# A change to a kernel

A Trainium2 kernel in raw Bass. Each change is traced through the code before it is run; then its result is given, and at the end why.

## The kernel

This version passes the check below.

~~~python
import concourse.bass as bass
from concourse import mybir
from concourse.alu_op_type import AluOpType
from contextlib import ExitStack
fp32 = mybir.dt.float32
i32 = mybir.dt.int32
ACT = mybir.ActivationFunctionType
BATCH, D, FIELDS = 512, 128, 26
NV = FIELDS + 1
TB = 128
TILES = BATCH // TB
N1, N2 = 512, 256
C1, C2 = N1 // 128, N2 // 128
QUADS, Q = 4, 32
SLOTS = NV - 1
ZC = -(-SLOTS // QUADS)
GRP = 4
GROUPS = -(-NV // GRP)
VPAD = 32
def members(g):
    return range(g * GRP, min((g + 1) * GRP, NV))
def pair_row(i):
    return D + i * (NV - 1) - i * (i - 1) // 2
def chunk_rows(c):
    return Q * min(QUADS, SLOTS - QUADS * c)
def dlrm_tower(nc, dense, ids, tables, w1, b1, w2, b2, w3, out):
    with ExitStack() as ctx:
        def sb(name, shape, dt=fp32):
            return ctx.enter_context(nc.sbuf_tensor(name, shape, dt))
        def pb(name, shape):
            return ctx.enter_context(nc.psum_tensor(name, shape, fp32))
        def sem(name):
            return ctx.enter_context(nc.semaphore(name))
        idx = sb("idx", [TB, TILES, FIELDS], i32)
        rows = sb("rows", [TB, NV, D])
        vecT = sb("vecT", [D, TB, VPAD])
        pairs = sb("pairs", [128, ZC, TB])
        ident = sb("ident", [128, 128])
        w1d = sb("w1d", [D, N1])
        w1e = sb("w1e", [D, N1])
        w1z = sb("w1z", [128, ZC, N1])
        w2s = sb("w2s", [128, C1, N2])
        w3s = sb("w3s", [128, C2])
        b1s = sb("b1s", [128, C1])
        b2s = sb("b2s", [128, C2])
        h1 = sb("h1", [128, C1, TB])
        h2 = sb("h2", [128, C2, TB])
        y = sb("y", [1, BATCH])
        turned = [pb(f"turned{k}", [128, GRP, TB]) for k in range(2)]
        gram = pb("gram", [128, TB // QUADS, Q])
        h1p = pb("h1p", [128, C1, TB])
        h2p = pb("h2p", [128, C2, TB])
        yp = pb("yp", [1, TB])
        ids_in = sem("ids_in")
        dense_in = sem("dense_in")
        w1z_in = sem("w1z_in")
        w1d_in = sem("w1d_in")
        small_in = sem("small_in")
        gathered = [sem(f"gathered{g}") for g in range(GROUPS)]
        ident_zero = sem("ident_zero")
        ident_ready = sem("ident_ready")
        w1z_zero = sem("w1z_zero")
        pairs_zero = sem("pairs_zero")
        w1d_ready = sem("w1d_ready")
        turn_done = sem("turn_done")
        vec_dve = sem("vec_dve")
        vec_act = sem("vec_act")
        gram_done = sem("gram_done")
        pairs_dve = sem("pairs_dve")
        pairs_act = sem("pairs_act")
        h1_done = sem("h1_done")
        h1_ready = sem("h1_ready")
        h2_done = sem("h2_done")
        h2_ready = sem("h2_ready")
        y_done = sem("y_done")
        y_ready = sem("y_ready")
        stored = sem("stored")
        block = ctx.enter_context(nc.Block())
        EVEN = len(range(0, GROUPS, 2))
        ODD = GROUPS - EVEN
        @block.sync
        def _(sp):
            sp.dma_start(idx[:, :, :], ids.rearrange("(t p) f -> p t f", p=TB)).then_inc(ids_in, 16)
            sp.dma_start(rows[:, 0, :], dense[0:TB, :]).then_inc(dense_in, 16)
            sp.dma_start(w1d[:, :], w1[0:D, :]).then_inc(w1d_in, 16)
            sp.dma_start(w1e[:, :], w1[w1.shape[0] - D:, :]).then_inc(w1d_in, 16)
            sp.wait_ge(w1z_zero, 1)
            for i in range(SLOTS):
                p = Q * (i % QUADS)
                n = NV - 1 - i
                sp.dma_start(w1z[p + i + 1:p + NV, i // QUADS, :],
                             w1[pair_row(i):pair_row(i) + n, :]).then_inc(w1z_in, 16)
            sp.dma_start(w2s[:, :, :], w2.rearrange("(c p) n -> p c n", p=128)).then_inc(small_in, 16)
            sp.dma_start(w3s[:, :], w3).then_inc(small_in, 16)
            sp.dma_start(b1s[:, :], b1).then_inc(small_in, 16)
            sp.dma_start(b2s[:, :], b2).then_inc(small_in, 16)
            with sp.Fori(1, TILES) as t:
                sp.wait_ge(turn_done, t * GROUPS - (GROUPS - 1))
                sp.dma_start(rows[:, 0, :], dense[bass.ds(t * TB, TB), :]).then_inc(dense_in, 16)
            sp.wait_ge(y_ready, TILES)
            sp.dma_start(out, y[:, :]).then_inc(stored, 16)
            sp.wait_ge(stored, 16)
        @block.gpsimd
        def _(pool):
            nc.gpsimd.memset(ident[:, :], 0.0).then_inc(ident_zero, 1)
            pool.wait_ge(ident_zero, 1)
            nc.gpsimd.affine_select(out=ident[:, :], in_=ident[:, :], compare_op=AluOpType.not_equal, fill=1.0,
                                    base=0, pattern=[[-1, 128]], channel_multiplier=1).then_inc(ident_ready, 1)
            pool.wait_ge(ids_in, 16)
            for t in range(TILES):
                for g in range(GROUPS):
                    if t > 0:
                        pool.wait_ge(turn_done, (t - 1) * GROUPS + g + 1)
                    for v in members(g):
                        if v == 0:
                            continue
                        pool.indirect_dma_start(rows[:, v, :], None, tables[v - 1][:, :],
                                                bass.IndirectOffsetOnAxis(ap=idx[:, t, v - 1:v], axis=0)
                                                ).then_inc(gathered[g], 16)
        @block.tensor
        def _(pe):
            def wait_bank(t, g, peeled):
                done, k = (vec_dve, EVEN) if g % 2 == 0 else (vec_act, ODD)
                n = t * k + g // 2
                if not (peeled and g < 2):
                    pe.wait_ge(done, n)
            def turn_tile(t, peeled=False):
                for g in range(GROUPS):
                    n = len([v for v in members(g) if v > 0])
                    pe.wait_ge(gathered[g], t * (16 * n) + 16 * n)
                    if g == 0:
                        pe.wait_ge(dense_in, t * 16 + 16)
                    wait_bank(t, g, peeled)
                    for v in members(g):
                        last = nc.tensor.transpose(turned[g % 2][:, v - g * GRP, :], rows[:, v, :], ident[:, :])
                    last.then_inc(turn_done, 1)
            def gram_tile(t, peeled=False):
                pe.wait_ge(vec_dve, t * EVEN + EVEN)
                pe.wait_ge(vec_act, t * ODD + ODD)
                for k in range(TB // QUADS):
                    for q in range(QUADS):
                        v = vecT[:, q * Q + k, :]
                        last = nc.tensor.matmul(gram[q * Q:q * Q + NV, k, 0:SLOTS], v[:, 0:NV], v[:, 0:SLOTS],
                                                start=True, stop=True)
                last.then_inc(gram_done, 1)
            def mlp_tile(t, peeled=False):
                for n in range(C1):
                    ns = slice(n * 128, (n + 1) * 128)
                    if n == 0 and peeled:
                        pe.wait_ge(w1d_ready, 1)
                    nc.tensor.matmul(h1p[:, n, :], w1d[:, ns], vecT[:, :, 0], start=True, stop=False)
                    if n == 0:
                        pe.wait_ge(pairs_dve, t + 1)
                        pe.wait_ge(pairs_act, t + 1)
                        if peeled:
                            pe.wait_ge(w1z_in, 16 * SLOTS)
                    for c in range(ZC):
                        k = chunk_rows(c)
                        last = nc.tensor.matmul(h1p[:, n, :], w1z[0:k, c, ns], pairs[0:k, c, :],
                                                start=False, stop=(c == ZC - 1))
                last.then_inc(h1_done, 1)
            def mlp2_tile(t, peeled=False):
                pe.wait_ge(h1_ready, t + 1)
                for m in range(C2):
                    for n in range(C1):
                        last = nc.tensor.matmul(h2p[:, m, :], w2s[:, n, m * 128:(m + 1) * 128], h1[:, n, :],
                                                start=(n == 0), stop=(n == C1 - 1))
                last.then_inc(h2_done, 1)
                pe.wait_ge(h2_ready, t + 1)
                for m in range(C2):
                    last = nc.tensor.matmul(yp[:, :], w3s[:, m:m + 1], h2[:, m, :],
                                            start=(m == 0), stop=(m == C2 - 1))
                last.then_inc(y_done, 1)
            pe.wait_ge(ident_ready, 1)
            turn_tile(0, True)
            gram_tile(0)
            mlp_tile(0, True)
            pe.wait_ge(small_in, 64)
            mlp2_tile(0)
            with pe.Fori(1, TILES) as t:
                turn_tile(t)
                gram_tile(t)
                mlp_tile(t)
                mlp2_tile(t)
        def pairs_copy(copy, s):
            for jm in range(QUADS):
                n = len(range(jm, SLOTS, QUADS))
                last = copy(pairs[jm * Q:jm * Q + NV, 0:n, s * Q:(s + 1) * Q],
                            gram[s * Q:s * Q + NV, :, jm:jm + (n - 1) * QUADS + 1:QUADS].rearrange("p k c -> p c k"))
            return last
        def vec_copy(copy, g):
            n = len(members(g))
            return copy(vecT[:, :, g * GRP:g * GRP + n].rearrange("p b v -> p v b"), turned[g % 2][:, 0:n, :])
        @block.vector
        def _(dve):
            nc.vector.memset(w1z[:, :, :], 0.0).then_inc(w1z_zero, 1)
            nc.vector.memset(pairs[:, :, :], 0.0).then_inc(pairs_zero, 1)
            dve.wait_ge(w1d_in, 32)
            nc.vector.tensor_tensor(w1d[:, :], w1d[:, :], w1e[:, :], AluOpType.add).then_inc(w1d_ready, 1)
            dve.wait_ge(pairs_zero, 1)
            def tile(t, peeled=False):
                for g in range(0, GROUPS, 2):
                    dve.wait_ge(turn_done, t * GROUPS + g + 1)
                    vec_copy(nc.vector.tensor_copy, g).then_inc(vec_dve, 1)
                dve.wait_ge(gram_done, t + 1)
                pairs_copy(nc.vector.tensor_copy, 0)
                pairs_copy(nc.vector.tensor_copy, 1).then_inc(pairs_dve, 1)
                dve.wait_ge(h2_done, t + 1)
                for m in range(C2):
                    last = nc.vector.tensor_scalar(h2[:, m, :], h2p[:, m, :], b2s[:, m:m + 1], 0.0,
                                                   AluOpType.add, AluOpType.max)
                last.then_inc(h2_ready, 1)
                dve.wait_ge(y_done, t + 1)
                nc.vector.tensor_copy(y[:, bass.ds(t * TB, TB)], yp[:, :]).then_inc(y_ready, 1)
            tile(0)
            with dve.Fori(1, TILES) as t:
                tile(t)
        @block.scalar
        def _(act):
            act.wait_ge(pairs_zero, 1)
            def tile(t, peeled=False):
                for g in range(1, GROUPS, 2):
                    act.wait_ge(turn_done, t * GROUPS + g + 1)
                    vec_copy(nc.scalar.copy, g).then_inc(vec_act, 1)
                act.wait_ge(gram_done, t + 1)
                pairs_copy(nc.scalar.copy, 2)
                pairs_copy(nc.scalar.copy, 3).then_inc(pairs_act, 1)
                act.wait_ge(h1_done, t + 1)
                for n in range(C1):
                    last = nc.scalar.activation(h1[:, n, :], h1p[:, n, :], ACT.Relu, bias=b1s[:, n:n + 1])
                last.then_inc(h1_ready, 1)
            act.wait_ge(small_in, 64)
            tile(0)
            with act.Fori(1, TILES) as t:
                tile(t)
INPUTS = (["r_dense_features", "ids"] + [f"tbl_{f}" for f in range(FIELDS)]
          + ["W_top1", "b_top1", "W_top2", "b_top2", "W_top3"])
def kernel(**inputs):
    import numpy as np
    import concourse.bacc as bacc
    from concourse import mybir
    from concourse.bass_utils import run_bass_kernel_spmd as run
    nc = bacc.Bacc("TRN2", target_bir_lowering=False, num_devices=1)
    arrays, ap = {}, {}
    for name in INPUTS:
        a = np.asarray(inputs[name])
        if name in ("b_top1", "b_top2", "W_top3"):
            a = a.reshape(-1, 128).T
        a = np.ascontiguousarray(a)
        arrays["in_" + name] = a
        ap[name] = nc.dram_tensor("in_" + name, a.shape, mybir.dt.from_np(a.dtype), kind="ExternalInput").ap()
    out = nc.dram_tensor("out_y", (1, BATCH), mybir.dt.float32, kind="ExternalOutput").ap()
    dlrm_tower(nc, ap["r_dense_features"], ap["ids"], [ap[f"tbl_{f}"] for f in range(FIELDS)],
               ap["W_top1"], ap["b_top1"], ap["W_top2"], ap["b_top2"], ap["W_top3"], out)
    r = run(nc, [arrays], core_ids=[0])
    return r.results[0]["out_y"].reshape(BATCH, 1)
~~~

## The check

Each version is built for the chip and then run in the instruction-level simulator with its race detector on. The run must end, and the outputs must be finite and agree with the reference within bounds. A version can fail by a data race, a semaphore race, a deadlock, NaN or inf, wrong values, a read of memory that it has not written, or a refusal by the build. The simulator fills memory that was never written with NaN and refuses most reads of bytes that still belong to an earlier tile.

## Change 1, to the kernel above

~~~diff
--- before.py
+++ after.py
@@ -3,6 +3,7 @@
 from concourse.alu_op_type import AluOpType
 from contextlib import ExitStack
 fp32 = mybir.dt.float32
+fp32r = mybir.dt.float32r
 i32 = mybir.dt.int32
 ACT = mybir.ActivationFunctionType
 BATCH, D, FIELDS = 512, 128, 26
@@ -15,15 +16,36 @@
 SLOTS = NV - 1
 ZC = -(-SLOTS // QUADS)
 GRP = 4
-GROUPS = -(-NV // GRP)
 VPAD = 32
-def members(g):
-    return range(g * GRP, min((g + 1) * GRP, NV))
+SHARE = 125
+PICKED = [6, 7, 8, 11, 12, 13, 14]
+EARLY = 2
+BATCH_K = 8
+GRAMS = TB // QUADS // BATCH_K
+def runs(vectors):
+    out = []
+    for v in vectors:
+        if out and out[-1][-1] == v - 1 and len(out[-1]) < GRP:
+            out[-1].append(v)
+        else:
+            out.append([v])
+    return out
+GROUPS = runs([v for v in range(1, NV) if v - 1 not in PICKED])
+NG = len(GROUPS)
+EVEN, ODD = len(GROUPS[0::2]), len(GROUPS[1::2])
+WHOLE = [0] + [f + 1 for f in PICKED]
+WHOLE_RUNS = runs(WHOLE)
 def pair_row(i):
     return D + i * (NV - 1) - i * (i - 1) // 2
 def chunk_rows(c):
     return Q * min(QUADS, SLOTS - QUADS * c)
-def dlrm_tower(nc, dense, ids, tables, w1, b1, w2, b2, w3, out):
+def dlrm_tower(nc, dense, ids, ids_by_field, tables, w1, b1, w2, b2, w3, out):
+    LOTS = {f: tables[f].shape[0] // SHARE for f in PICKED}
+    MOST = max(LOTS.values())
+    for f in PICKED:
+        assert LOTS[f] * SHARE == tables[f].shape[0]
+    NP = len(PICKED)
+    FIRST = [sum(LOTS[f] for f in PICKED[:m]) for m in range(NP)]
     with ExitStack() as ctx:
         def sb(name, shape, dt=fp32):
             return ctx.enter_context(nc.sbuf_tensor(name, shape, dt))
@@ -32,6 +54,14 @@
         def sem(name):
             return ctx.enter_context(nc.semaphore(name))
         idx = sb("idx", [TB, TILES, FIELDS], i32)
+        idb = sb("idb", [128, 2, BATCH], i32)
+        rowid = sb("rowid", [128, 2, MOST])
+        raw = sb("raw", [SHARE, 2, MOST, D])
+        hi = sb("hi", [SHARE, 2, MOST, D], fp32r)
+        lo = sb("lo", [SHARE, 2, MOST, D], fp32r)
+        onehot = sb("onehot", [SHARE, 2, MOST, BATCH], fp32r)
+        whole = sb("whole", [D, 1 + NP, BATCH])
+        drows = sb("drows", [TB, TILES, D])
         rows = sb("rows", [TB, NV, D])
         vecT = sb("vecT", [D, TB, VPAD])
         pairs = sb("pairs", [128, ZC, TB])
@@ -47,24 +77,35 @@
         h2 = sb("h2", [128, C2, TB])
         y = sb("y", [1, BATCH])
         turned = [pb(f"turned{k}", [128, GRP, TB]) for k in range(2)]
-        gram = pb("gram", [128, TB // QUADS, Q])
+        gram = [pb(f"gram{k}", [128, BATCH_K, 128]) for k in range(2)]
         h1p = pb("h1p", [128, C1, TB])
         h2p = pb("h2p", [128, C2, TB])
-        yp = pb("yp", [1, TB])
+        yp = h2p[0:1, 0, :]
+        picked_acc = [gram[k][:, 0:GRP, :].rearrange("p a b -> p (a b)") for k in range(2)]
         ids_in = sem("ids_in")
+        idb_in = [sem(f"idb_in{k}") for k in range(2)]
+        table_in = [sem(f"table_in{k}") for k in range(2)]
         dense_in = sem("dense_in")
         w1z_in = sem("w1z_in")
         w1d_in = sem("w1d_in")
         small_in = sem("small_in")
-        gathered = [sem(f"gathered{g}") for g in range(GROUPS)]
+        gathered = [sem(f"gathered{g}") for g in range(NG)]
         ident_zero = sem("ident_zero")
         ident_ready = sem("ident_ready")
+        rowid_ready = sem("rowid_ready")
         w1z_zero = sem("w1z_zero")
-        pairs_zero = sem("pairs_zero")
+        pads_zero = sem("pads_zero")
         w1d_ready = sem("w1d_ready")
+        hi_ready = sem("hi_ready")
+        lo_ready = sem("lo_ready")
+        onehot_ready = sem("onehot_ready")
+        picked = sem("picked")
+        whole_ready = sem("whole_ready")
+        dense_turned = sem("dense_turned")
         turn_done = sem("turn_done")
         vec_dve = sem("vec_dve")
         vec_act = sem("vec_act")
+        spread = sem("spread")
         gram_done = sem("gram_done")
         pairs_dve = sem("pairs_dve")
         pairs_act = sem("pairs_act")
@@ -76,163 +117,262 @@
         y_ready = sem("y_ready")
         stored = sem("stored")
         block = ctx.enter_context(nc.Block())
-        EVEN = len(range(0, GROUPS, 2))
-        ODD = GROUPS - EVEN
         @block.sync
         def _(sp):
             sp.dma_start(idx[:, :, :], ids.rearrange("(t p) f -> p t f", p=TB)).then_inc(ids_in, 16)
-            sp.dma_start(rows[:, 0, :], dense[0:TB, :]).then_inc(dense_in, 16)
+            def load_table(m):
+                f, k = PICKED[m], m % 2
+                if m >= 2:
+                    sp.wait_ge(lo_ready, m - 1)
+                    sp.wait_ge(onehot_ready, FIRST[m - 1])
+                src = tables[f].rearrange("(p c) d -> p c d", c=LOTS[f])
+                whole_shares = SHARE - SHARE % 15
+                for a, b in ((0, whole_shares), (whole_shares, SHARE)):
+                    sp.dma_start(raw[a:b, k, 0:LOTS[f], :], src[a:b, :, :]).then_inc(table_in[k], 16)
+                sp.dma_start(idb[:, k, :], ids_by_field[f:f + 1, :].to_broadcast([128, BATCH])).then_inc(idb_in[k], 16)
+            def load_w1z(i):
+                p, n = Q * (i % QUADS), NV - 1 - i
+                sp.dma_start(w1z[p + i + 1:p + NV, i // QUADS, :],
+                             w1[pair_row(i):pair_row(i) + n, :]).then_inc(w1z_in, 16)
+            load_table(0)
+            load_table(1)
+            sp.dma_start(drows[:, :, :], dense.rearrange("(t p) d -> p t d", p=TB)).then_inc(dense_in, 16)
             sp.dma_start(w1d[:, :], w1[0:D, :]).then_inc(w1d_in, 16)
             sp.dma_start(w1e[:, :], w1[w1.shape[0] - D:, :]).then_inc(w1d_in, 16)
-            sp.wait_ge(w1z_zero, 1)
-            for i in range(SLOTS):
-                p = Q * (i % QUADS)
-                n = NV - 1 - i
-                sp.dma_start(w1z[p + i + 1:p + NV, i // QUADS, :],
-                             w1[pair_row(i):pair_row(i) + n, :]).then_inc(w1z_in, 16)
-            sp.dma_start(w2s[:, :, :], w2.rearrange("(c p) n -> p c n", p=128)).then_inc(small_in, 16)
-            sp.dma_start(w3s[:, :], w3).then_inc(small_in, 16)
             sp.dma_start(b1s[:, :], b1).then_inc(small_in, 16)
             sp.dma_start(b2s[:, :], b2).then_inc(small_in, 16)
-            with sp.Fori(1, TILES) as t:
-                sp.wait_ge(turn_done, t * GROUPS - (GROUPS - 1))
-                sp.dma_start(rows[:, 0, :], dense[bass.ds(t * TB, TB), :]).then_inc(dense_in, 16)
+            sp.dma_start(w3s[:, :], w3).then_inc(small_in, 16)
+            sp.dma_start(w2s[:, :, :], w2.rearrange("(c p) n -> p c n", p=128)).then_inc(small_in, 16)
+            sp.wait_ge(w1z_zero, 1)
+            per = -(-SLOTS // (NP - 2))
+            for m in range(2, NP):
+                load_table(m)
+                for i in range((m - 2) * per, min((m - 1) * per, SLOTS)):
+                    load_w1z(i)
             sp.wait_ge(y_ready, TILES)
             sp.dma_start(out, y[:, :]).then_inc(stored, 16)
             sp.wait_ge(stored, 16)
         @block.gpsimd
         def _(pool):
+            for k, f in enumerate((PICKED[0], PICKED[1])):
+                c = sorted(set(LOTS.values()))[k] if k < len(set(LOTS.values())) else MOST
+                nc.gpsimd.iota(rowid[:, k, 0:c], pattern=[[1, c]], base=0, channel_multiplier=c,
+                               allow_small_or_imprecise_dtypes=True).then_inc(rowid_ready, 1)
             nc.gpsimd.memset(ident[:, :], 0.0).then_inc(ident_zero, 1)
             pool.wait_ge(ident_zero, 1)
             nc.gpsimd.affine_select(out=ident[:, :], in_=ident[:, :], compare_op=AluOpType.not_equal, fill=1.0,
                                     base=0, pattern=[[-1, 128]], channel_multiplier=1).then_inc(ident_ready, 1)
             pool.wait_ge(ids_in, 16)
             for t in range(TILES):
-                for g in range(GROUPS):
+                for g, group in enumerate(GROUPS):
                     if t > 0:
-                        pool.wait_ge(turn_done, (t - 1) * GROUPS + g + 1)
-                    for v in members(g):
-                        if v == 0:
-                            continue
+                        pool.wait_ge(turn_done, (t - 1) * NG + g + 1)
+                    for v in group:
                         pool.indirect_dma_start(rows[:, v, :], None, tables[v - 1][:, :],
                                                 bass.IndirectOffsetOnAxis(ap=idx[:, t, v - 1:v], axis=0)
                                                 ).then_inc(gathered[g], 16)
         @block.tensor
         def _(pe):
-            def wait_bank(t, g, peeled):
-                done, k = (vec_dve, EVEN) if g % 2 == 0 else (vec_act, ODD)
-                n = t * k + g // 2
-                if not (peeled and g < 2):
-                    pe.wait_ge(done, n)
-            def turn_tile(t, peeled=False):
-                for g in range(GROUPS):
-                    n = len([v for v in members(g) if v > 0])
-                    pe.wait_ge(gathered[g], t * (16 * n) + 16 * n)
-                    if g == 0:
-                        pe.wait_ge(dense_in, t * 16 + 16)
-                    wait_bank(t, g, peeled)
-                    for v in members(g):
-                        last = nc.tensor.transpose(turned[g % 2][:, v - g * GRP, :], rows[:, v, :], ident[:, :])
-                    last.then_inc(turn_done, 1)
-            def gram_tile(t, peeled=False):
+            def pick(m):
+                f, k = PICKED[m], m % 2
+                pe.wait_ge(hi_ready, m + 1)
+                pe.wait_ge(lo_ready, m + 1)
+                if m >= 2:
+                    pe.wait_ge(whole_ready, m)
+                for c in range(LOTS[f]):
+                    pe.wait_ge(onehot_ready, FIRST[m] + c + 1)
+                    nc.tensor.matmul(picked_acc[k], hi[:, k, c, :], onehot[:, k, c, :], start=(c == 0), stop=False)
+                    last = nc.tensor.matmul(picked_acc[k], lo[:, k, c, :], onehot[:, k, c, :],
+                                            start=False, stop=(c == LOTS[f] - 1))
+                last.then_inc(picked, 1)
+            def turn(t, g, free=True):
+                group = GROUPS[g]
+                pe.wait_ge(gathered[g], t * (16 * len(group)) + 16 * len(group))
+                if free:
+                    if g % 2 == 0:
+                        pe.wait_ge(vec_dve, t * EVEN + g // 2)
+                    else:
+                        pe.wait_ge(vec_act, t * ODD + g // 2)
+                for n, v in enumerate(group):
+                    last = nc.tensor.transpose(turned[g % 2][:, n, :], rows[:, v, :], ident[:, :])
+                last.then_inc(turn_done, 1)
+            def products(t):
                 pe.wait_ge(vec_dve, t * EVEN + EVEN)
                 pe.wait_ge(vec_act, t * ODD + ODD)
-                for k in range(TB // QUADS):
-                    for q in range(QUADS):
-                        v = vecT[:, q * Q + k, :]
-                        last = nc.tensor.matmul(gram[q * Q:q * Q + NV, k, 0:SLOTS], v[:, 0:NV], v[:, 0:SLOTS],
+                pe.wait_ge(spread, t + 1)
+                for n in range(GRAMS):
+                    if n >= 2:
+                        pe.wait_ge(pairs_dve, t * GRAMS + n - 1)
+                        pe.wait_ge(pairs_act, t * GRAMS + n - 1)
+                    for k in range(BATCH_K):
+                        four = vecT[:, n * BATCH_K + k::Q, :]
+                        last = nc.tensor.matmul(gram[n % 2][:, k, 0:QUADS * SLOTS], four, four[:, :, 0:SLOTS],
                                                 start=True, stop=True)
-                last.then_inc(gram_done, 1)
-            def mlp_tile(t, peeled=False):
+                    last.then_inc(gram_done, 1)
+            def layers(t):
                 for n in range(C1):
                     ns = slice(n * 128, (n + 1) * 128)
-                    if n == 0 and peeled:
-                        pe.wait_ge(w1d_ready, 1)
-                    nc.tensor.matmul(h1p[:, n, :], w1d[:, ns], vecT[:, :, 0], start=True, stop=False)
+                    nc.tensor.matmul(h1p[:, n, :], w1d[:, ns], whole[:, 0, bass.ds(t * TB, TB)], start=True, stop=False)
                     if n == 0:
-                        pe.wait_ge(pairs_dve, t + 1)
-                        pe.wait_ge(pairs_act, t + 1)
-                        if peeled:
-                            pe.wait_ge(w1z_in, 16 * SLOTS)
+                        pe.wait_ge(pairs_dve, t * GRAMS + GRAMS)
+                        pe.wait_ge(pairs_act, t * GRAMS + GRAMS)
                     for c in range(ZC):
                         k = chunk_rows(c)
                         last = nc.tensor.matmul(h1p[:, n, :], w1z[0:k, c, ns], pairs[0:k, c, :],
                                                 start=False, stop=(c == ZC - 1))
-                last.then_inc(h1_done, 1)
-            def mlp2_tile(t, peeled=False):
-                pe.wait_ge(h1_ready, t + 1)
+                    last.then_inc(h1_done, 1)
                 for m in range(C2):
                     for n in range(C1):
+                        if m == 0:
+                            pe.wait_ge(h1_ready, t * C1 + n + 1)
                         last = nc.tensor.matmul(h2p[:, m, :], w2s[:, n, m * 128:(m + 1) * 128], h1[:, n, :],
                                                 start=(n == 0), stop=(n == C1 - 1))
                 last.then_inc(h2_done, 1)
                 pe.wait_ge(h2_ready, t + 1)
                 for m in range(C2):
-                    last = nc.tensor.matmul(yp[:, :], w3s[:, m:m + 1], h2[:, m, :],
-                                            start=(m == 0), stop=(m == C2 - 1))
+                    last = nc.tensor.matmul(yp, w3s[:, m:m + 1], h2[:, m, :], start=(m == 0), stop=(m == C2 - 1))
                 last.then_inc(y_done, 1)
             pe.wait_ge(ident_ready, 1)
-            turn_tile(0, True)
-            gram_tile(0)
-            mlp_tile(0, True)
+            pe.wait_ge(dense_in, 16)
+            for t in range(TILES):
+                last = nc.tensor.transpose(turned[1][:, t, :], drows[:, t, :], ident[:, :])
+            last.then_inc(dense_turned, 1)
+            for m in range(NP):
+                pick(m)
+                if 1 <= m <= NG:
+                    if m == 2:
+                        pe.wait_ge(whole_ready, 1)
+                    turn(0, m - 1, free=(m > 2))
+            for g in range(NP - 1, NG):
+                turn(0, g)
+            pe.wait_ge(whole_ready, 1 + NP)
+            pe.wait_ge(w1d_ready, 1)
+            pe.wait_ge(w1z_in, 16 * SLOTS)
             pe.wait_ge(small_in, 64)
-            mlp2_tile(0)
-            with pe.Fori(1, TILES) as t:
-                turn_tile(t)
-                gram_tile(t)
-                mlp_tile(t)
-                mlp2_tile(t)
-        def pairs_copy(copy, s):
+            with pe.Fori(0, TILES - 1) as t:
+                products(t)
+                for g in range(EARLY):
+                    turn(t + 1, g)
+                layers(t)
+                for g in range(EARLY, NG):
+                    turn(t + 1, g)
+            products(TILES - 1)
+            layers(TILES - 1)
+        def pairs_copy(copy, s, n):
             for jm in range(QUADS):
-                n = len(range(jm, SLOTS, QUADS))
-                last = copy(pairs[jm * Q:jm * Q + NV, 0:n, s * Q:(s + 1) * Q],
-                            gram[s * Q:s * Q + NV, :, jm:jm + (n - 1) * QUADS + 1:QUADS].rearrange("p k c -> p c k"))
+                slots = len(range(jm, SLOTS, QUADS))
+                a = s * SLOTS + jm
+                last = copy(pairs[jm * Q:jm * Q + NV, 0:slots, s * Q + n * BATCH_K:s * Q + (n + 1) * BATCH_K],
+                            gram[n % 2][s * Q:s * Q + NV, :, a:a + (slots - 1) * QUADS + 1:QUADS]
+                            .rearrange("p k c -> p c k"))
             return last
         def vec_copy(copy, g):
-            n = len(members(g))
-            return copy(vecT[:, :, g * GRP:g * GRP + n].rearrange("p b v -> p v b"), turned[g % 2][:, 0:n, :])
+            v, n = GROUPS[g][0], len(GROUPS[g])
+            return copy(vecT[:, :, v:v + n].rearrange("p b v -> p v b"), turned[g % 2][:, 0:n, :])
         @block.vector
         def _(dve):
-            nc.vector.memset(w1z[:, :, :], 0.0).then_inc(w1z_zero, 1)
-            nc.vector.memset(pairs[:, :, :], 0.0).then_inc(pairs_zero, 1)
-            dve.wait_ge(w1d_in, 32)
-            nc.vector.tensor_tensor(w1d[:, :], w1d[:, :], w1e[:, :], AluOpType.add).then_inc(w1d_ready, 1)
-            dve.wait_ge(pairs_zero, 1)
-            def tile(t, peeled=False):
-                for g in range(0, GROUPS, 2):
-                    dve.wait_ge(turn_done, t * GROUPS + g + 1)
+            def split_and_mark(m):
+                f, k = PICKED[m], m % 2
+                dve.wait_ge(hi_ready, m + 1)
+                if m >= 2:
+                    dve.wait_ge(picked, m - 1)
+                nc.vector.tensor_tensor(lo[:, k, 0:LOTS[f], :], raw[:, k, 0:LOTS[f], :],
+                                        hi[:, k, 0:LOTS[f], :].bitcast(fp32), AluOpType.subtract).then_inc(lo_ready, 1)
+                dve.wait_ge(idb_in[k], 16 * (m // 2 + 1))
+                kind = sorted(set(LOTS.values())).index(LOTS[f])
+                for c in range(LOTS[f]):
+                    nc.vector.tensor_scalar(onehot[:, k, c, :], idb[0:SHARE, k, :], rowid[0:SHARE, kind, c:c + 1],
+                                            None, AluOpType.is_equal).then_inc(onehot_ready, 1)
+            def group_copies(t, groups):
+                for g in groups:
+                    dve.wait_ge(turn_done, t * NG + g + 1)
                     vec_copy(nc.vector.tensor_copy, g).then_inc(vec_dve, 1)
-                dve.wait_ge(gram_done, t + 1)
-                pairs_copy(nc.vector.tensor_copy, 0)
-                pairs_copy(nc.vector.tensor_copy, 1).then_inc(pairs_dve, 1)
+            def pair_copies(t):
+                for n in range(GRAMS):
+                    dve.wait_ge(gram_done, t * GRAMS + n + 1)
+                    pairs_copy(nc.vector.tensor_copy, 0, n)
+                    pairs_copy(nc.vector.tensor_copy, 1, n).then_inc(pairs_dve, 1)
+            def ends(t):
                 dve.wait_ge(h2_done, t + 1)
                 for m in range(C2):
                     last = nc.vector.tensor_scalar(h2[:, m, :], h2p[:, m, :], b2s[:, m:m + 1], 0.0,
                                                    AluOpType.add, AluOpType.max)
                 last.then_inc(h2_ready, 1)
                 dve.wait_ge(y_done, t + 1)
-                nc.vector.tensor_copy(y[:, bass.ds(t * TB, TB)], yp[:, :]).then_inc(y_ready, 1)
-            tile(0)
-            with dve.Fori(1, TILES) as t:
-                tile(t)
+                nc.vector.tensor_copy(y[:, bass.ds(t * TB, TB)], yp).then_inc(y_ready, 1)
+            nc.vector.memset(vecT[:, :, NV:VPAD], 0.0)
+            nc.vector.memset(pairs[:, :, :], 0.0).then_inc(pads_zero, 1)
+            dve.wait_ge(rowid_ready, 2)
+            split_and_mark(0)
+            nc.vector.memset(w1z[:, :, :], 0.0).then_inc(w1z_zero, 1)
+            for m in range(1, NP):
+                split_and_mark(m)
+                if m >= 2 and m % 2 == 0 and m - 2 < NG:
+                    group_copies(0, [m - 2])
+            group_copies(0, [g for g in range(0, NG, 2) if g > NP - 3])
+            dve.wait_ge(w1d_in, 32)
+            nc.vector.tensor_tensor(w1d[:, :], w1d[:, :], w1e[:, :], AluOpType.add).then_inc(w1d_ready, 1)
+            with dve.Fori(0, TILES - 1) as t:
+                pair_copies(t)
+                group_copies(t + 1, range(0, EARLY, 2))
+                ends(t)
+                group_copies(t + 1, range(EARLY + EARLY % 2, NG, 2))
+            pair_copies(TILES - 1)
+            ends(TILES - 1)
         @block.scalar
         def _(act):
-            act.wait_ge(pairs_zero, 1)
-            def tile(t, peeled=False):
-                for g in range(1, GROUPS, 2):
-                    act.wait_ge(turn_done, t * GROUPS + g + 1)
+            def upper(m):
+                f, k = PICKED[m], m % 2
+                act.wait_ge(table_in[k], 32 * (m // 2 + 1))
+                if m >= 2:
+                    act.wait_ge(picked, m - 1)
+                nc.scalar.copy(hi[:, k, 0:LOTS[f], :], raw[:, k, 0:LOTS[f], :]).then_inc(hi_ready, 1)
+            def keep(m):
+                act.wait_ge(picked, m + 1)
+                nc.scalar.copy(whole[:, 1 + m, :], picked_acc[m % 2]).then_inc(whole_ready, 1)
+            def spread_whole(t):
+                at = 0
+                for run in WHOLE_RUNS:
+                    last = nc.scalar.copy(vecT[:, :, run[0]:run[-1] + 1].rearrange("p b v -> p v b"),
+                                          whole[:, at:at + len(run), bass.ds(t * TB, TB)])
+                    at += len(run)
+                last.then_inc(spread, 1)
+            def group_copies(t, groups):
+                for g in groups:
+                    act.wait_ge(turn_done, t * NG + g + 1)
                     vec_copy(nc.scalar.copy, g).then_inc(vec_act, 1)
-                act.wait_ge(gram_done, t + 1)
-                pairs_copy(nc.scalar.copy, 2)
-                pairs_copy(nc.scalar.copy, 3).then_inc(pairs_act, 1)
-                act.wait_ge(h1_done, t + 1)
+            def pair_copies(t):
+                for n in range(GRAMS):
+                    act.wait_ge(gram_done, t * GRAMS + n + 1)
+                    pairs_copy(nc.scalar.copy, 2, n)
+                    pairs_copy(nc.scalar.copy, 3, n).then_inc(pairs_act, 1)
+            def hidden(t):
                 for n in range(C1):
-                    last = nc.scalar.activation(h1[:, n, :], h1p[:, n, :], ACT.Relu, bias=b1s[:, n:n + 1])
-                last.then_inc(h1_ready, 1)
+                    act.wait_ge(h1_done, t * C1 + n + 1)
+                    nc.scalar.activation(h1[:, n, :], h1p[:, n, :], ACT.Relu, bias=b1s[:, n:n + 1]).then_inc(h1_ready, 1)
+            upper(0)
+            act.wait_ge(dense_turned, 1)
+            nc.scalar.copy(whole[:, 0, :], turned[1][:, :, :].rearrange("p a b -> p (a b)")).then_inc(whole_ready, 1)
+            upper(1)
+            for m in range(NP):
+                keep(m)
+                if m + 2 < NP:
+                    upper(m + 2)
+                if m >= 2 and m % 2 == 0 and m - 1 < NG:
+                    group_copies(0, [m - 1])
+            group_copies(0, [g for g in range(1, NG, 2) if g > NP - 2])
+            act.wait_ge(whole_ready, 1 + NP)
+            act.wait_ge(pads_zero, 1)
             act.wait_ge(small_in, 64)
-            tile(0)
-            with act.Fori(1, TILES) as t:
-                tile(t)
+            spread_whole(0)
+            with act.Fori(0, TILES - 1) as t:
+                pair_copies(t)
+                spread_whole(t + 1)
+                group_copies(t + 1, range(1, EARLY, 2))
+                hidden(t)
+                group_copies(t + 1, range(EARLY + 1 - EARLY % 2, NG, 2))
+            pair_copies(TILES - 1)
+            hidden(TILES - 1)
 INPUTS = (["r_dense_features", "ids"] + [f"tbl_{f}" for f in range(FIELDS)]
           + ["W_top1", "b_top1", "W_top2", "b_top2", "W_top3"])
 def kernel(**inputs):
@@ -249,8 +389,10 @@
         a = np.ascontiguousarray(a)
         arrays["in_" + name] = a
         ap[name] = nc.dram_tensor("in_" + name, a.shape, mybir.dt.from_np(a.dtype), kind="ExternalInput").ap()
+    arrays["in_ids_by_field"] = np.ascontiguousarray(arrays["in_ids"].T)
+    ids_by_field = nc.dram_tensor("in_ids_by_field", (FIELDS, BATCH), mybir.dt.int32, kind="ExternalInput").ap()
     out = nc.dram_tensor("out_y", (1, BATCH), mybir.dt.float32, kind="ExternalOutput").ap()
-    dlrm_tower(nc, ap["r_dense_features"], ap["ids"], [ap[f"tbl_{f}"] for f in range(FIELDS)],
+    dlrm_tower(nc, ap["r_dense_features"], ap["ids"], ids_by_field, [ap[f"tbl_{f}"] for f in range(FIELDS)],
                ap["W_top1"], ap["b_top1"], ap["W_top2"], ap["b_top2"], ap["W_top3"], out)
     r = run(nc, [arrays], core_ids=[0])
     return r.results[0]["out_y"].reshape(BATCH, 1)
~~~

### Trace

1. The diff in order.
   - Header: adds `fp32r`, `PICKED`, `EARLY`, `BATCH_K`, `runs`, the list `GROUPS`, and `WHOLE_RUNS`.
   - SBUF: adds `idb`, `rowid`, `raw`, `hi`, `lo`, `onehot`, `whole`, `drows`.
   - PSUM: `gram` becomes two tensors [128, 8, 128], `yp` becomes a slice of `h2p`, and `picked_acc` aliases the gram tensors.
   - Semaphores: about a dozen new ones; `pads_zero` replaces `pairs_zero`.
   - Sync: table loads on two slots, with `w1z` loads interleaved.
   - Pool: adds iotas; the gather loop runs over the new groups.
   - TensorE: adds `pick`, `turn`, `products`, `layers`. In `layers`, `h1_done` moves inside the `n` loop.
   - VectorE: adds split and one-hot. ScalarE: adds `upper`, `keep`, `spread_whole`, and per-`n` waits in `hidden`.
   - Host: adds the transposed ids.

2. Groups. The picked vectors are 7, 8, 9, 12, 13, 14, 15. The remaining runs are [1-4], [5,6], [10,11], [16-19], [20-23], [24-26], so NG=6, EVEN=3, ODD=3. `WHOLE_RUNS` is [0], [7-9], [12-15], with `at` = 0, 1, 4, which matches `whole` slots 0, 1-3, 4-7. Every vector 0..26 is written once.

3. PSUM space. `turned` takes 2 banks, each `gram` is 4096 bytes or 2 banks (4 in all), `h1p` is 4*128*4 = 2048 bytes or 1 bank, and `h2p` lies within 1. The total is 8 banks, which fits. The highest gram output is 4*26 = 104 columns at a 128 stride, so none crosses a bank. `picked_acc` is 512 fp32, exactly the first bank.

4. SBUF space. The terms that do not depend on `MOST` are about 85 KB, and each lot adds 7176 bytes. Table sizes are not printed, so the total cannot be formed. Nor can the assertion on `SHARE` or the number of distinct lot counts be decided. `raw` as `(p c)` and iota p*c+j agree.

5. Can a table slot be overwritten too early? `load_table(2)` waits `lo_ready` 1 and `onehot_ready` FIRST[1], so table 0's split and every one-hot are finished. The split itself waited for `hi_ready` 1, so `upper(0)` has read `raw`. For m=6 the values are 5 and FIRST[5], the same relation. The `table_in[k]` waits are 32, 64, 96, 128, and each next pair is issued only after the former was consumed. `idb_in` behaves likewise. No mixed count arises.

6. Can `hi`, `lo` or `onehot` change while TensorE reads them? `upper(m)` and `split_and_mark(m)` wait `picked` m-1, which is `pick(m-2)` finished. That matmul waited for `lo_ready`, so VectorE's own read of `hi` is also over. `pick(m)` waits `whole_ready` m: the dense copy contributes 1 and `keep(m-2)` brings it to m. The accumulator is free.

7. Does the prologue deadlock? TensorE m=1 turns group 0. At m=2 it turns group 1, after dense has been read from `turned[1]`. At m=3 it needs `vec_dve` 1, given after split 2. At m=4 it needs `vec_act` 1, given after `keep(2)`, `upper(4)` and turn 2. At m=5 it needs `vec_dve` 2, after split 4 and turn 3. At m=6 it needs `vec_act` 2, after `upper(6)` and turn 4. VectorE copies 0, 2, 4 and ScalarE copies 1, 3, 5. Table 2 waits `w1z_zero`, given after split 0, which of the tables needs only table 0. No cycle. The `w1z` loads use per=6: 0-5, 6-11, 12-17, 18-23, 24-25, total 26.

8. The removed VectorE wait on `pairs_zero`: can `pairs_copy` meet the memset? VectorE waits `gram_done`, TensorE waited `spread`, and ScalarE waited `pads_zero` before the first spread. This chain orders the memset first, including the earlier `vecT` padding memset on VectorE's FIFO.

9. Gram values. `vecT[:, n*8+k::32, :]` gives 4 batch columns by 32 vectors, so the output partition is q*32+v and the column is q'*26+slot. The copy takes `s*SLOTS+jm`; for s=3, jm=1 the end is 79+24+1=104, inside the written range. Destination columns s*32+n*8..+8 match. VectorE reads quadrants 0-1 and ScalarE 2-3, which the Trainium skill's PSUM page states may be accessed at the same time. Batch n=2 waits both copies of n=0 (value t*4+1). Sound.

10. Steady loop, t=0. `spread_whole(1)` follows `gram_done` 4, so `products(0)` has finished reading `vecT`. VectorE copies group 0 early, then 2, 4; ScalarE copies group 1 early, then 3, 5. `turn(1,0)` waits `vec_dve` 3 and the last, `turn(3,5)`, waits `vec_act` 11. Counts close with no cycle.

11. Is the `yp` alias safe? TensorE writes it only after `h2_ready`, once VectorE has read `h2p`. The next tile's `h2p` write follows `pairs_dve` of t+1, issued behind the `y` copy on VectorE's FIFO. It closes.

12. `h1p` in `layers`. Each `n` ends with `last.then_inc(h1_done, 1)`. ScalarE runs `act.wait_ge(h1_done, t * C1 + n + 1)` and then the activation reading `h1p[:, n, :]`. For t=0, n=0: the value reaches 1 and ScalarE starts reading bytes 0-511 of the bank over partitions 0-127. TensorE has no wait before n=1; the `pairs` waits apply only at n==0. It writes bytes 512-1023 of the same bank on all four quadrants. Does anything hold it? The first `h1_ready` wait comes only in the `m` loop, after all four `n`. Nothing does.

13. Is that overlap a fault when the bytes differ? The Trainium skill's PSUM page states that TensorE writing and ScalarE reading one bank × quadrant collide even on disjoint columns, raising an error and returning wrong reads. The former code raised `h1_done` once, after n=3, which kept the two apart. The overlap repeats at n=1 and n=2 and on all four tiles. When ScalarE reads n=3, the bank is quiet.

14. Other same-bank pairs: `turned[0]` belongs to VectorE and `turned[1]` to ScalarE, each waited for before reuse. `keep(m)` reads the other gram tensor from `pick(m+1)`. `h2p` is read only after all of its matmuls. None adds a conflict.

15. Weighing: data flow, counts and indices close. The unprinted table sizes leave a small risk of a refusal. The one uncovered pair is TensorE's write of a later slice of `h1p` against ScalarE's read of `h1p[:, n, :]` in one 2 KiB bank, with no ordering and met in the first tile. The forecast is a PSUM bank conflict, reported as a data race.

Verdict before the run: it fails with a data race (chance of passing: 23 in 100).

### Result

The version was refused by the build.

~~~text
AssertionError: matmul: the stationary operand (lhsT) lowers to [[4096, 128], [1024, 4], [1, 32]], which must be a [K, M] pattern with exactly one free dimension (got 3 dims including the partition dim); slice or rearrange lhsT so its free dims merge (the compiler back end: "RHS AP can only have one free dimension")
  line 395, in kernel: dlrm_tower(nc, ap["r_dense_features"], ap["ids"], ids_by_field, [ap[f"tbl_{f}"] for f in range(FIELDS)],
  line 174, in dlrm_tower: @block.tensor
  line 253, in _: products(t)
  line 209, in products: last = nc.tensor.matmul(gram[n % 2][:, k, 0:QUADS * SLOTS], four, four[:, :, 0:SLOTS],
~~~

## Trying a fix

The build refuses the Gram `matmul` because `lhsT` has two free dimensions. The lowered pattern is 128 partitions, then 4 at step 1024, then 32 at step 1. The changed line `four = vecT[:, n * BATCH_K + k::Q, :]` takes every 32nd batch column, and a column holds `VPAD` = 32 values, so the step is 32*32 = 1024. The two dimensions would merge only at a step of 32. A repair must supply 128 contiguous values and send each product to its own batch. Taking batches 4j to 4j+3, with j = `n * BATCH_K + k`, leaves the layout of `vecT` alone. Quadrant s then holds batch 4j+s, so `pairs_copy` must write at step `QUADS`. The other stationary operands printed have one free dimension.

~~~diff
--- before.py
+++ after.py
@@ -206,6 +206,8 @@
                         pe.wait_ge(pairs_act, t * GRAMS + n - 1)
                     for k in range(BATCH_K):
-                        four = vecT[:, n * BATCH_K + k::Q, :]
-                        last = nc.tensor.matmul(gram[n % 2][:, k, 0:QUADS * SLOTS], four, four[:, :, 0:SLOTS],
+                        j = n * BATCH_K + k
+                        four = vecT[:, j * QUADS:(j + 1) * QUADS, :]
+                        last = nc.tensor.matmul(gram[n % 2][:, k, 0:QUADS * SLOTS],
+                                                four.rearrange("p b v -> p (b v)"), four[:, :, 0:SLOTS],
                                                 start=True, stop=True)
                     last.then_inc(gram_done, 1)
@@ -263,5 +265,6 @@
                 slots = len(range(jm, SLOTS, QUADS))
                 a = s * SLOTS + jm
-                last = copy(pairs[jm * Q:jm * Q + NV, 0:slots, s * Q + n * BATCH_K:s * Q + (n + 1) * BATCH_K],
+                last = copy(pairs[jm * Q:jm * Q + NV, 0:slots,
+                                  n * BATCH_K * QUADS + s:(n + 1) * BATCH_K * QUADS:QUADS],
                             gram[n % 2][s * Q:s * Q + NV, :, a:a + (slots - 1) * QUADS + 1:QUADS]
                             .rearrange("p k c -> p c k"))
~~~

The stationary operand becomes 128 values at step 1. Each copy writes eight columns, n*32+s+4k, and the sixteen pairs of n and s cover all 128 batches once, so `h1p` keeps its order. No semaphore or space total changes. VectorE and ScalarE now write interleaved but disjoint words of `pairs`. The VectorE and ScalarE blocks had not been built when the refusal came, and the overlap on the `h1p` bank from step 12 remains, so a hidden second fault is the main risk. Chance of passing: 72 in 100.

The patched version failed with a data race.

~~~text
PsumBankConflict: PSUM bank conflict (core 0): Activation READ(h1p) and the earlier PE WRITE(h1p) both use PSUM bank 6, partitions 0-31, and nothing orders them: the earlier instruction is PE instruction #198 and engine Activation is only synchronized with PE instructions through #189. Two engines may not access one 2048-byte PSUM bank within the same 32-partition quadrant at the same time, reads included and whether or not their bytes overlap (here partitions 0-127 on PE and 0-127 on Activation): the bank is one single-ported RAM per partition and the hardware does not arbitrate. On trn2 the NEFF runs to completion and NRT reports TRAINIUM_NC_ERROR_TYPE_PSUM_COLLISION (NRT_EXEC_COMPLETED_WITH_ERR, code 1004), a colliding read can return corrupted data and a colliding Activation or DVE write is mostly dropped; measured for every pairing of a PE write, an Activation read or write and a DVE read or write in one block, clean across quadrants and across banks. Order the two with a semaphore wait, or put them on different banks. (neuron-cc's scheduler fences such pairs, in a pass concours
~~~

### A second try, on top of the first

The first fault is gone: the build accepts the Gram operand, and the fault it hid, found in steps 12 and 13, now shows. The message is cut at its end. ScalarE's read of `h1p` in bank 6 is synchronized with TensorE only through #189, and the write is #198. In `layers` the increment of `h1_done` stands inside the `n` loop, so `hidden` reads slice n after n+1 increments while TensorE goes on to slice n+1. `h1p` takes 4*128*4 = 2048 bytes, one bank. A repair must hold every read until all four slices are written. All eight banks are taken, so the order must come from the semaphore: one increment per tile and a wait for `t + 1`. `h2_done` already follows all its matmuls.

~~~diff
--- before.py
+++ after.py
@@ -223,5 +223,5 @@
                         last = nc.tensor.matmul(h1p[:, n, :], w1z[0:k, c, ns], pairs[0:k, c, :],
                                                 start=False, stop=(c == ZC - 1))
-                    last.then_inc(h1_done, 1)
+                last.then_inc(h1_done, 1)
                 for m in range(C2):
                     for n in range(C1):
@@ -351,6 +351,6 @@
                     pairs_copy(nc.scalar.copy, 3, n).then_inc(pairs_act, 1)
             def hidden(t):
+                act.wait_ge(h1_done, t + 1)
                 for n in range(C1):
-                    act.wait_ge(h1_done, t * C1 + n + 1)
                     nc.scalar.activation(h1[:, n, :], h1p[:, n, :], ACT.Relu, bias=b1s[:, n:n + 1]).then_inc(h1_ready, 1)
             upper(0)
~~~

TensorE completes its matmuls in order, so the one increment after the last slice covers every write to `h1p`. ScalarE still raises `h1_ready` four times a tile, and TensorE waits for all four before its next tile's first write, so the reverse order holds as well. No cycle arises, since `layers` waits for nothing from `hidden` before that increment. What is left is a later fault beyond the first tile's hidden layer, such as the reuse of `h2p` or a value error from the new column order. Chance of passing: 87 in 100.

The patched version passed the check.

The pass covers both patches together; the patched version was not run on a chip. It cures both faults: `lhsT` has one free dimension, and no activation reads `h1p` before the tile's last write. Given up is the overlap of `hidden` with the later slices' matmuls. Try 2's "so the order must come from the semaphore" is too strong: slices could alias the `gram` banks after the `pairs` waits, as `picked_acc` does earlier. Its "must hold every read until all four slices are written" is too strong as well: within the one bank, TensorE could instead wait for the read of slice n before it writes slice n+1. Try 1's "must supply 128 contiguous values" is also too strong: the message asks for one free dimension, which 128 values at any one constant step give.

## Why change 1 failed

The rule that decides the case is the builder's: in a matmul with no `perf_mode`, as here, the free dimensions of the stationary operand have to merge into one. The earlier kernel kept it with `v[:, 0:NV]`, taken from one batch column. The second fault breaks the rule of the Trainium skill's PSUM page that two engines are kept apart by bank × quadrant. A single `h1_done` after the last slice kept that rule before the change.

On a chip. The build refuses this version, so no program exists and nothing reaches a chip.

The trace in hindsight. Step 9 went wrong. It read "`vecT[:, n*8+k::32, :]` gives 4 batch columns by 32 vectors", checked output partitions and columns, and closed with "Sound". It never wrote down the operand's steps or asked whether the operand could be loaded as 128 stationary columns.

Steps 12 and 13 found the second fault. The build stopped before it could show, and the run of the first try then reported it. The patched version raises `h1_done` once per tile and passes.

Step 15 called the `h1p` pair "the one uncovered pair" and ranked this run-time fault first, although a refusal by the build comes before any run. It limited the risk of a refusal to table sizes. The counts in steps 5 and 10 recount correctly.

To carry over. When a change batches several slices into one matmul's stationary operand, write out its [step, count] pairs from the tensor's declared shape and check that the free dims merge into one. Do this before ranking run-time hazards, since a refusal by the build comes first and can hide them.
